# A change to a kernel

A Trainium2 kernel in raw Bass. Each change is traced through the code before it is run; then its result is given, and at the end why.

## The inputs

From the reference program:

~~~python
kernel_name = 'mk_xattn_ffn_d2_seqx_r4_407cd9'
~~~

The reference program's inputs, by name, type and shape:

~~~text
x: float32 [2, 1024, 256]
ctx_1024: float32 [2, 77, 256]
L0_xattn_w_q: float32 [256, 256]
L0_xattn_w_kv: float32 [256, 32]
L0_xattn_w_concat: float32 [256, 256]
L0_ffn_router_w: float32 [8, 256]
L0_ffn_gate_w: float32 [8, 1024, 256]
L0_ffn_up_w: float32 [8, 1024, 256]
L0_ffn_down_w: float32 [8, 256, 1024]
L1_xattn_Wq: float32 [256, 256]
L1_xattn_bq: float32 [256]
L1_xattn_Wk: float32 [256, 256]
L1_xattn_bk: float32 [256]
L1_xattn_Wv: float32 [256, 256]
L1_xattn_bv: float32 [256]
L1_ffn_gate_w: float32 [8, 256]
L1_ffn_w1: float32 [8, 256, 256]
L1_ffn_w2: float32 [8, 256, 256]
L1_ffn_w3: float32 [8, 256, 256]
L1_ffn_w1s: float32 [1, 256, 256]
L1_ffn_w2s: float32 [1, 256, 256]
L1_ffn_w3s: float32 [1, 256, 256]
~~~

## The kernel

This version passes the check below. Parts that the changes do not touch are left out, as marked.

~~~python
import numpy as np
import concourse.bass as bass
from concourse import mybir
from contextlib import ExitStack
P = 128
D = 256
KC = D // P
BATCH, SEQ, NKEY = 2, 1024, 77
NT = BATCH * SEQ // P
GT = 4
NG = NT // GT
GW = GT * P
# ... lines 13 to 20 left out
E = 8
# ... lines 22 to 24 left out
ROWS = NT * P + 2 * P
# ... lines 26 to 30 left out
class Count:
    def __init__(self, sem):
        self.sem, self.base, self.n, self.start = sem, 0, 0, 0
# ... lines 34 to 44 left out
def build_program(nc, A):
# ... lines 46 to 49 left out
    with ctx:
        sem = lambda name: ctx.enter_context(nc.semaphore(name))
# ... lines 52 to 55 left out
        res_d = nc.dram_tensor("res_d", [ROWS, D], f32).ap()
        out_d = A["out"]
        def sb(name, shape, dt=f32, stack=ctx):
            return stack.enter_context(nc.sbuf_tensor(name, shape, dt))
# ... lines 60 to 88 left out
        x_all = sb("x_all", [P, NT, D])
        lg = sb("lg", [P, NT, E])
        mhalf = sb("mhalf", [P, GT])
        def norm_set(n):
            d = {k: sb(f"{k}_{n}", shape, dt) for k, shape, dt in (
                ("st", [P, GT, 6], f32), ("mv", [P, GT, 2], f32), ("rs", [P, GT], f32), ("x", [P, GT, D], f32),
                ("t_hi", [P, KC, GW], f32r), ("t_lo", [P, KC, GW], f32r))}
            d.update({k: sem(f"n{n}_{k}") for k in ("var", "rstd", "xn", "mm", "hi", "lo")})
            return d
        na, nb = norm_set("a"), norm_set("b")
# ... lines 99 to 138 left out
        a_cur = sb("a_cur", [P, GT, D], f32, a0)
# ... lines 140 to 170 left out
        pt1_hi, pt1_lo = sb("pt1_hi", [NKEY, GT, P], f32r, t1), sb("pt1_lo", [NKEY, GT, P], f32r, t1)
        p1 = sb("p1", [P, GT, KP], f32, t1)
        m1 = sb("m1", [P, GT], f32, t1)
        den1 = sb("den1", [P, GT], f32, t1)
        ws_hi, ws_lo = sb("ws_hi", [P, 3, KC, D], f32r, t1), sb("ws_lo", [P, 3, KC, D], f32r, t1)
        sgs = sb("sgs", [P, KC, GW], f32, t1)
        hfs = sb("hfs", [P, KC, GW], f32, t1)
        hs_hi, hs_lo = sb("hs_hi", [P, KC, GW], f32r, t1), sb("hs_lo", [P, KC, GW], f32r, t1)
# ... lines 179 to 181 left out
        ps = ctx.enter_context(nc.psum_tensor("ps", [P, 8, 512], f32))
        x_first, x_in, c_in, w_in0, l1_in, ws_in = sem("x_first"), sem("x_in"), sem("c_in"), sem("w_in0"), sem("l1_in"), sem("ws_in")
        zeros_ok, const_ok = sem("zeros_ok"), sem("const_ok")
        pool_ch, dve_ch = sem("pool_ch"), sem("dve_ch")
        zero_st, pad_st, kv_mm, kv_sb, kv_st, kv_ld, kv_hi, kv_lo = (sem(n) for n in (
            "zero_st", "pad_st", "kv_mm", "kv_sb", "kv_st", "kv_ld", "kv_hi", "kv_lo"))
        ws0_hi, ws0_lo = sem("ws0_hi"), sem("ws0_lo")
        kp_mm, kp_sb, g_mm, g_hs, g_ls, v1_mm, v1_hs, v1_ls = (sem(n) for n in (
            "kp_mm", "kp_sb", "g_mm", "g_hs", "g_ls", "v1_mm", "v1_hs", "v1_ls"))
        q_mm, q_hi, q_lo = sem("q_mm"), sem("q_hi"), sem("q_lo")
        q_cp, s_mm, s_max, pt0_mm, pt1_mm, mt_mm, mt_ok, pt_hs, pt_ls, sh_mm, s_exp, pv_mm, a_ok = (sem(n) for n in (
            "q_cp", "s_mm", "s_max", "pt0_mm", "pt1_mm", "mt_mm", "mt_ok", "pt_hs", "pt_ls", "sh_mm", "s_exp",
            "pv_mm", "a_ok"))
        ac_ok, at_mm, at_hi, at_lo, cc_mm, x1_ok, x1_st, xn_st, xm_st = (sem(n) for n in (
            "ac_ok", "at_mm", "at_hi", "at_lo", "cc_mm", "x1_ok", "x1_st", "xn_st", "xm_st"))
        lg_mm, lg_ok = [sem(f"lg_mm{n}") for n in range(2)], sem("lg_ok")
        def route_sems(n):
# ... lines 199 to 205 stand in the diff
            "sgu_mm", "ss_ok", "shf_ok", "sh_hi", "sh_lo", "sd_mm", "so_ok", "so_st", "wss_hi", "wss_lo"))
        def ffn_sems(n):
            return {k: sem(f"f{n}_{k}") for k in ("idx", "w_hi", "w_lo", "xt_mm", "xt_hi", "xt_lo", "gu_mm",
                                                  "silu", "h_mul", "h_hi", "h_lo", "d_mm", "y_ok", "y_st")}
        f0, f1 = ffn_sems(0), ffn_sems(1)
        w_in = [sem(f"w_in_{b}") for b in range(NB0)]
        x0_in, x1_in = sem("x0_in"), [sem(f"x1_in{p}") for p in range(2)]
        x_sc = [sem(f"x_sc{h}") for h in range(2)]
        wd_hi, wd_lo = sem("wd_hi"), sem("wd_lo")
        passed = sem("passed")
        block = ctx.enter_context(nc.Block())
        def mm(out, w, x, start, stop):
            return nc.tensor.matmul(out, w, x, start=start, stop=stop, skip_group_check=True)
        def mm3(out, pairs):
            for n, (wh, wl, xh, xl) in enumerate(pairs):
                mm(out, wh, xh, n == 0, False)
                mm(out, wh, xl, False, False)
                last = mm(out, wl, xh, False, n == len(pairs) - 1)
            return last
# ... lines 225 to 228 left out
        def group(t, g):
            return t[:, ds(g * GT, GT), :]
        def rows(t, g):
            return t[ds(g * GW, GW), :].rearrange("(t p) d -> p t d", p=P)
# ... lines 233 to 239 left out
        def _(sp):
            for g in range(NG):
                sp.dma_start(x_all[:, g * GT:(g + 1) * GT, :], A["x"][:, g * GT:(g + 1) * GT, :]
# ... lines 243 to 254 left out
            sp.dma_start(res_d[NT * P:ROWS, :].rearrange("(h p) d -> p h d", p=P),
# ... lines 256 to 280 left out
            with sp.Fori(0, NG) as g:
                sp.wait_ge(x1_ok, 2 * g + 2)
                sp.dma_start(rows(res_d, g), group(x_all, g)).then_inc(x1_st, 16)
                sp.wait_ge(nb["xn"], g + 1)
                sp.dma_start(rows(xn_d, g), nb["x"][:, :, :]).then_inc(xn_st, 16)
            sp.wait_ge(r0["eid"], 1)
            def load0(t, first=False):
                e = sp.value_load(eid[0][0:1, ds(t, 1)], min_val=0, max_val=E - 1)
                for b in range(NB0):
                    if not first:
                        sp.wait_ge(f0["w_lo"], (t - 1) * NB0 + b + 1)
                    sp.dma_start(wr[:, b, :], A["w0"][ds(e * (NB0 * P) + b * P, P), :]).then_inc(w_in[b], 16)
            load0(0, True)
            with sp.Fori(1, ST) as t:
                load0(t)
            sp.wait_ge(f0["w_lo"], NB0 * ST)
# ... lines 297 to 305 stand in the diff
                sp.wait_ge(so_ok, 2 * g + 2)
                sp.dma_start(rows(out_d, g), group(x_all, g)).then_inc(so_st, 16)
            sp.wait_ge(r1["eid"], 1)
            def load1(t, p, first=False):
                e = sp.value_load(eid[1][0:1, ds(t, 1)], min_val=0, max_val=E - 1)
                for b, (name, n, lo) in enumerate((("w1gu", WB, f1["w_lo"]), ("w1d", WB // 2, wd_lo))):
                    if not first:
                        sp.wait_ge(lo, t - 1)
                    sp.dma_start(wr[:, 2 * p + b, 0:n], A[name][ds(e * P, P), :]).then_inc(w_in[2 * p + b], 16)
            load1(0, 0, True)
            load1(1, 1, True)
            with sp.Fori(1, ST // 2) as i:
                load1(2 * i, 0)
                load1(2 * i + 1, 1)
            load1(ST - 1, 0)
            for s, v in ((f1["y_st"], 32 * ST), (so_st, 16 * NG), (pad_st, 32), (xm_st, 16 * NG), (xn_st, 16 * NG),
# ... lines 322 to 324 left out
        def _(pool):
            g = nc.gpsimd
            ch = Count(pool_ch)
            def link(ins):
                ins.then_inc(ch.sem, 1)
                pool.wait_ge(ch.sem, ch.up())
# ... lines 331 to 374 left out
            def copy_a(gr):
                g.tensor_copy(a_cur[:, :, :], group(a_all, gr)).then_inc(ac_ok, 1)
            copy_a(0)
            with pool.Fori(1, NG) as gr:
# ... lines 379 to 381 left out
                root(nb, gr - 1)
                ch.leave(NG - 1)
            root(nb, NG - 1)
            s_hi32, s_lo32 = s_hi[:, :, :].bitcast(f32), s_lo[:, :, :].bitcast(f32)
            def weigh_one_hots(n, r):
                for h in range(2):
                    pool.wait_ge(r["place"], h + 1)
                    ts = slice(h * NT // 2, (h + 1) * NT // 2)
                    for c in range(2):
                        for k, val in enumerate((tok1[:, ts], s_hi32[:, c, ts], s_lo32[:, c, ts])[:1 if n == 0 else 3]):
                            ins = g.tensor_tensor(oha[:, c, ts, k, :], oh_a[:, c, ts, :], b_tile(val, SH), ALU.mult)
                    ins.then_inc(r["oha"], 1)
            def indices(idx, dst, src, t):
                g.tensor_copy(dst, src[:, ds(2 * t, 2)]).then_inc(idx.sem, 1)
                pool.wait_ge(idx.sem, idx.up())
# ... lines 397 to 407 left out
            weigh_one_hots(0, r0)
            pool.wait_ge(r0["tab"], 1)
            pool.wait_ge(xn_st, 16 * NG)
# ... lines 411 to 419 left out
            def add0(t, first=False):
# ... lines 421 to 424 left out
                scatter_add(res_d, 0, f0)
# ... lines 426 to 436 left out
            with pool.Fori(0, NG - 2) as gr:
                ch.enter(gr, 2)
                root(nb, NG + gr)
                root(na, NG + gr + 2)
                ch.leave(NG - 2)
            root(nb, 2 * NG - 2)
            root(nb, 2 * NG - 1)
            weigh_one_hots(1, r1)
            pool.wait_ge(r1["tab"], 1)
# ... lines 446 to 478 left out
        def _(act):
# ... lines 480 to 507 left out
            def step(n, u, prev=True, cur=True):
                if prev:
                    act.wait_ge(pt0_mm, n)
                    copy(pt_hi[:, 0:3, :], ps[:, 4, 0:3 * P]).then_inc(pt_hs, 1)
                if cur:
                    act.wait_ge(mt_mm, n + 1)
                    copy(mT[:, u, :], ps[0:UH, 5, 3 * P:4 * P]).then_inc(mt_ok, 1)
                if prev:
                    act.wait_ge(pt1_mm, n)
                    copy(pt_hi[:, 3:5, :], ps[:, 5, 0:2 * P]).then_inc(pt_hs, 1)
                if cur:
# ... lines 519 to 521 left out
            step(0, 0, prev=False)
# ... lines 523 to 526 left out
            step(2 * NT, 0, cur=False)
            def project(g, cur=True, prev=True):
                if cur:
                    for c in range(KC):
                        act.wait_ge(at_mm, KC * g + c + 1)
                        copy(na["t_hi"][:, c, :], ps[:, c, :]).then_inc(at_hi, 1)
                if prev:
                    split_hi(nb, g - 1, 4)
            project(0, prev=False)
            with act.Fori(1, NG) as g:
                project(g)
            project(NG, cur=False)
            def route(r):
                act.wait_ge(r["sub"], 1)
                s.activation(pr[:, :, :], pr[:, :, :], ACT.Exp).then_inc(r["exp"], 1)
            route(r0)
# ... lines 543 to 571 left out
            x_hi(f0, 0)
            tile0(0, first=True)
            with act.Fori(1, ST - 1) as t:
                tile0(t)
            tile0(ST - 1, more=False)
            act.wait_ge(ws_in, 16)
            copy(ws_hi[:, :, :, :], wsr).then_inc(wss_hi, 1)
            def group1(g, a=True, b=True):
                if a:
                    split_hi(na, NG + g, 0)
                    act.wait_ge(l_max, g + 1)
                    for j in range(GT):
                        s.activation(p1[:, j, 0:NKEY], ps[:, 0, j * KP:j * KP + NKEY], ACT.Exp, bias=m1[:, j:j + 1],
                                     scale=D ** -0.5, accum_out=den1[:, j:j + 1]).then_inc(l_exp, 1)
                if b:
                    split_hi(nb, NG + g - 1, 2)
# ... lines 588 to 593 stand in the diff
                        s.activation(sgs[:, c, :], ps[:, 4 + 2 * c, :], ACT.Silu).then_inc(ss_ok, 1)
                    for c in range(KC):
                        act.wait_ge(shf_ok, KC * (g - 1) + c + 1)
                        copy(hs_hi[:, c, :], hfs[:, c, :]).then_inc(sh_hi, 1)
            group1(0, b=False)
# ... lines 599 to 605 stand in the diff
                copy(w_hi[:, 2 * p + b, 0:n], wr[:, 2 * p + b, 0:n]).then_inc((f1["w_hi"], wd_hi)[b], 1)
            def scale1(i, p):
                act.wait_ge(x1_in[p], 32 * (i + 1))
                alone(act)
                s.activation(xr[:, p, 0, :], xr[:, p, 0, :], ACT.Copy, scale=score[:, ds(4 * i + 2 * p, 1)]
                             ).then_inc(x_sc[0], 1)
            def y1(t, p, first=False):
                if not first:
                    act.wait_ge(f1["y_st"], 32 * (t - 1))
                for half in range(2):
                    act.wait_ge(f1["d_mm"], 2 * t + half + 1)
                    copy(ye[:, p, half, :], ps[:, 4 + half, 0:D]).then_inc(f1["y_ok"], 1)
            def tile1(i, p, x1=True, x2=True, x3=True, prev=1):
                t, o = 2 * i + p, 1 - p
                act.wait_ge(f1["gu_mm"], t + 1)
                s.activation(sg[:, p, :], ps[:, 2 * p, :], ACT.Silu).then_inc(f1["silu"], 1)
# ... lines 622 to 627 left out
                if prev:
                    y1(t - 1, o, first=prev == 2)
# ... lines 630 to 641 left out
            tile1(0, 0, prev=0)
            tile1(0, 1, prev=2)
            tile1(1, 0, prev=2)
# ... lines 645 to 653 left out
        def _(dve):
            v = nc.vector
            ch = Count(dve_ch)
            def link(ins):
                ins.then_inc(ch.sem, 1)
                dve.wait_ge(ch.sem, ch.up())
            def sub(o, a, b):
                return v.tensor_tensor(o, a, b, ALU.subtract)
            def statistics(n, src):
                alone(dve)
                for j in range(GT):
                    ins = v.bn_stats(n["st"][:, j, :], src(j))
                link(ins)
                alone(dve)
                for j in range(GT):
                    ins = v.bn_aggr(n["mv"][:, j, :], n["st"][:, j, :])
                ins.then_inc(n["var"], 1)
            def normalise(n, k, src):
                dve.wait_ge(n["rstd"], k + 1)
                for j in range(GT):
                    ins = v.tensor_scalar(n["x"][:, j, :], src(j), n["mv"][:, j, 0:1], n["rs"][:, j:j + 1],
                                          ALU.subtract, ALU.mult)
                ins.then_inc(n["xn"], 1)
            def split_lo(n, k, b0):
                for c in range(KC):
                    dve.wait_ge(n["hi"], KC * k + c + 1)
                    sub(n["t_lo"][:, c, :], ps[:, b0 + c, :], n["t_hi"][:, c, :]).then_inc(n["lo"], 1)
            def tile_of(g):
                return lambda j: x_all[:, ds(g * GT + j, 1), :].rearrange("p a d -> p (a d)")
# ... lines 683 to 691 left out
            sub(wq_lo[:, :, :], wraw[:, :, :], wq_hi[:, :, :]).then_inc(ws0_lo, 1)
            sub(wc_lo[:, :, :], wraw2[:, :, :], wc_hi[:, :, :]).then_inc(ws0_lo, 1)
            sub(rw_lo[:, :, :, :], rw[:, :, :, :], rw_hi[:, :, :, :]).then_inc(ws0_lo, 1)
            def queries(g, more=True):
                if more:
                    statistics(na, tile_of(g + 1))
                split_lo(na, g, 0)
                if more:
                    dve.wait_ge(na["mm"], KC * (g + 1))
                    normalise(na, g + 1, tile_of(g + 1))
                for c in range(KC):
                    dve.wait_ge(q_hi, KC * g + c + 1)
                    sub(q_all[:, 2 * c + 1, ds(g * GW, GW)], ps[:, 2 + c, :], q_all[:, 2 * c, ds(g * GW, GW)]
                        ).then_inc(q_lo, 1)
            dve.wait_ge(x_first, 16)
            statistics(na, tile_of(0))
            normalise(na, 0, tile_of(0))
# ... lines 709 to 715 left out
            sub(k_lo[:, :, :], kraw[:, :, :], k_hi[:, :, :]).then_inc(kv_lo, 1)
            sub(v_lo[:, :, :, :], vraw[:, :, :, :], v_hi[:, :, :, :]).then_inc(kv_lo, 1)
# ... lines 718 to 720 left out
            for c in range(KC):
                dve.wait_ge(g_hs, KC)
                sub(g_lo[:, c, :, 0:NKEY], ps[:, 1 + c, 0:BATCH * NKEY].rearrange("p (b k) -> p b k", b=BATCH),
# ... lines 724 to 728 left out
            for b in range(BATCH):
                sub(vp_lo[:, b, :], ps[0:NKEY, 3 + b, 0:D], vp_hi[:, b, :]).then_inc(v1_ls, 1)
# ... lines 731 to 735 left out
            def step(n, u, i1, prev=True, nxt=True):
                w = 1 - u
                if prev:
                    dve.wait_ge(pt_hs, 2 * n - 1)
                    sub(pt_lo[:, 0:3, :], ps[:, 4, 0:3 * P].rearrange("p (c n) -> p c n", c=3), pt_hi[:, 0:3, :]).then_inc(pt_ls, 1)
                    dve.wait_ge(pt_hs, 2 * n)
                    sub(pt_lo[:, 3:5, :], ps[:, 5, 0:2 * P].rearrange("p (c n) -> p c n", c=2), pt_hi[:, 3:5, :]).then_inc(pt_ls, 1)
                if nxt:
                    top_of(n + 1, w)
                if prev:
# ... lines 746 to 748 left out
                    v.tensor_tensor(a_all[:, ds(i1, 1), w * P:(w + 1) * P].rearrange("p a (h c) -> p (a h) c", c=DH),
                                    o[:, :, 0:DH], rden[:, w, :].rearrange("p (h o) -> p h o", o=1).to_broadcast([P, UH, DH]),
                                    ALU.mult).then_inc(a_ok, 1)
            top_of(0, 0)
            step(0, 0, 0, prev=False)
            step(1, 1, 0)
            with dve.Fori(1, NT - 1) as i:
                ch.enter(i, 2, 1)
                step(2 * i, 0, i - 1)
                step(2 * i + 1, 1, i)
                ch.leave(NT - 2)
            step(2 * NT - 2, 0, NT - 2)
            step(2 * NT - 1, 1, NT - 1, nxt=False)
            step(2 * NT, 0, NT - 1, nxt=False)
            def project(g, cur=True, prev=True, last=True):
                if cur:
# ... lines 765 to 770 stand in the diff
                                  ).then_inc(lg_ok, 1)
                if cur:
                    for h in range(2):
                        dve.wait_ge(cc_mm, 2 * g + h + 1)
# ... lines 775 to 788 stand in the diff
                ch.enter(g, 1, 2)
# ... lines 790 to 797 stand in the diff
                link(v.tensor_reduce(mx[:, :], pr[:, :, :], AX.X, ALU.add))
                link(v.reciprocal(mx[:, :], mx[:, :]))
                link(v.tensor_tensor(pr[:, :, :], pr[:, :, :], b_tile(mx[:, :]), ALU.mult))
                for c in range(2):
                    link(v.tensor_reduce(top[:, c, :], pr[:, :, :], AX.X, ALU.max))
                    link(v.tensor_tensor(key[:, :, :], pr[:, :, :], b_tile(top[:, c, :]), ALU.is_equal))
                    link(v.tensor_tensor(key[:, :, :], key[:, :, :], rank_e[:, :, :], ALU.mult))
                    link(v.tensor_reduce(mx[:, :], key[:, :, :], AX.X, ALU.max))
                    link(v.tensor_tensor(oh[:, c, :, :], key[:, :, :], b_tile(mx[:, :]), ALU.is_equal))
                    if c == 0:
                        link(v.scalar_tensor_tensor(pr[:, :, :], oh[:, 0, :, :], -2.0, pr[:, :, :], ALU.mult, ALU.add))
                v.tensor_tensor(msk[:, :, :], oh[:, 0, :, :], oh[:, 1, :, :], ALU.add).then_inc(r["msk"], 1)
                if n == 0:
                    link(v.tensor_tensor(mx[:, :], top[:, 0, :], top[:, 1, :], ALU.add))
                    link(v.reciprocal(mx[:, :], mx[:, :]))
                    for c in range(2):
                        link(v.tensor_tensor(wts[:, c, :], top[:, c, :], mx[:, :], ALU.mult))
                    link(v.tensor_tensor(key[:, :, :], oh[:, 0, :, :], b_tile(wts[:, 0, :]), ALU.mult))
                    link(v.tensor_tensor(tmp3[:, :, :], oh[:, 1, :, :], b_tile(wts[:, 1, :]), ALU.mult))
                    link(v.tensor_tensor(key[:, :, :], key[:, :, :], tmp3[:, :, :], ALU.add))
                    v.tensor_reduce(wsum[:, :], key[:, :, :].rearrange("p t e -> p e t"), AX.X, ALU.add).then_inc(ws_ok, 1)
# ... lines 819 to 824 stand in the diff
                                          tot[:, :, :].rearrange("p e t -> p (e t)"), 0.0, ALU.mult, ALU.add))
                link(v.tensor_reduce(n_e[:, :], tot[:, :, :], AX.X, ALU.add))
                link(v.tensor_tensor(cmp_k[:, :, :], b_tile(n_e[:, :]), step_k[:, :, :], ALU.is_gt))
                link(v.tensor_reduce(c_e[:, :], cmp_k[:, :, :], AX.X, ALU.add))
                link(v.tensor_tensor_scan(cb_e[:, :], ones[:, 0:E], c_e[:, :], 0.0, ALU.mult, ALU.add))
                link(sub(d_e[:, :], cb_e[:, :], c_e[:, :]))
                link(v.scalar_tensor_tensor(d_e[:, :], d_e[:, :], float(FT),
                                            cum[:, :, NT - 1:NT].rearrange("p e o -> p (e o)"), ALU.mult, ALU.subtract))
                link(v.tensor_tensor(d_e[:, :], d_e[:, :], n_e[:, :], ALU.add))
                link(sub(cum[:, :, :], cum[:, :, :], tot[:, :, :]))
                link(v.tensor_tensor(cum[:, :, :], cum[:, :, :], b_tile(d_e[:, :], NT), ALU.add))
                link(v.tensor_tensor(slot[:, :, :], ps[:, 0, 0:P].rearrange("p (t e) -> p t e", e=E),
                                     cum[:, :, :].rearrange("p e t -> p t e"), ALU.add))
                for c in range(2):
                    link(v.tensor_tensor(key[:, :, :], oh[:, c, :, :], slot[:, :, :], ALU.mult))
                    link(v.tensor_reduce(slot2[:, c, :], key[:, :, :], AX.X, ALU.add))
# ... lines 841 to 845 left out
                for h in range(2):
# ... lines 847 to 850 left out
                    ins.then_inc(r["place"], 1)
                link(v.tensor_tensor(cmp_t[:, :, :], tile_t[:, :, :], b_row(cb_e[:, 0:E - 1], ST + 1), ALU.is_ge))
                link(v.tensor_reduce(eid_f[:, :], cmp_t[:, :, :], AX.X, ALU.add))
                v.tensor_copy(eid[n][:, :], eid_f[0:1, :]).then_inc(r["eid"], 1)
                for h in range(2):
                    ts = slice(h * NT // 2, (h + 1) * NT // 2)
                    for c in range(2):
                        v.tensor_tensor(ohb[:, c, ts, :], b_row(iota_p[:, :], NT // 2), b_tile(sb_f[:, c, ts], P),
                                        ALU.is_equal).then_inc(r["ohb"], 1)
                if n == 0:
                    dve.wait_ge(ws_mm, 1)
                    link(v.tensor_scalar(d_e[:, :], n_e[:, :], 1.0, None, ALU.max))
                    link(v.reciprocal(d_e[:, :], d_e[:, :]))
                    link(v.tensor_tensor(mw_e[:, :], ps[:, 1, 0:E], d_e[:, :], ALU.mult))
                    link(v.tensor_tensor(cmp_m[:, :, :], iota_m[:, :, :], b_tile(eid_f[:, :]), ALU.is_equal))
# ... lines 866 to 871 stand in the diff
                link(v.tensor_scalar(gat_f[:, :], inv[:, 0, :], -1.0, 0.0, ALU.add, ALU.max))
                link(v.tensor_copy(gat[n][:, :], gat_f[:, :]))
                link(v.tensor_scalar(inv[:, 0, :], inv[:, 0, :], 0.0, None, ALU.is_equal))
                link(v.tensor_tensor(inv[:, 0, :], inv[:, 0, :], pad_row[:, :, :].rearrange("p t h -> p (t h)"), ALU.mult))
                if n == 1:
                    link(v.tensor_tensor(score[:, :], inv[:, 1, :], inv[:, 2, :], ALU.add))
# ... lines 878 to 884 stand in the diff
            def x_lo(f, t, p=0):
                dve.wait_ge(f["xt_hi"], t + 1)
                sub(xe_lo[:, p, :, :].rearrange("p c n -> p (c n)"), ps[:, 6 + p, :],
                    xe_hi[:, p, :, :].rearrange("p c n -> p (c n)")).then_inc(f["xt_lo"], 1)
            def tile0(t, more=True):
                for q in range(G0):
                    dve.wait_ge(f0["silu"], G0 * t + q + 1)
                    v.tensor_tensor(hf[:, q % 2, :], ps[:, 2 + q % 2, :], sg[:, q % 2, :], ALU.mult).then_inc(f0["h_mul"], 1)
                    if more and q < G0 - 1:
                        w0_lo(t + 1, q)
                    dve.wait_ge(f0["h_hi"], G0 * t + q + 1)
                    sub(h_lo[:, q, :, :].rearrange("p c n -> p (c n)"), hf[:, q % 2, :],
                        h_hi[:, q, :, :].rearrange("p c n -> p (c n)")).then_inc(f0["h_lo"], 1)
                if more:
                    w0_lo(t + 1, G0 - 1)
                    x_lo(f0, t + 1)
                    w0_lo(t + 1, G0)
                    w0_lo(t + 1, G0 + 1)
            for b in range(NB0):
                w0_lo(0, b)
            x_lo(f0, 0)
            with dve.Fori(0, ST - 1) as t:
                tile0(t)
# ... lines 908 to 913 stand in the diff
                    statistics(nb, tile_of(g - 1))
# ... lines 915 to 921 stand in the diff
                        dve.wait_ge(xm_st, 16 * (g - 1))
                    normalise(nb, NG + g - 1, tile_of(g - 1))
                if d:
                    for h in range(2):
                        dve.wait_ge(sd_mm, 2 * (g - 2) + h + 1)
                        x2t = x_all[:, ds((g - 2) * GT + 2 * h, 2), :]
                        v.tensor_tensor(x2t, ps[:, 4 + h, :].rearrange("p (t d) -> p t d", t=2), x2t, ALU.add
                                        ).then_inc(so_ok, 1)
                if a:
                    dve.wait_ge(l_mm, g + 1)
                    link(v.tensor_reduce(m1[:, :], ps[:, 0, 0:GT * KP].rearrange("p (t k) -> p t k", k=KP)[:, :, 0:NKEY],
                                         AX.X, ALU.max))
                    v.tensor_scalar(m1[:, :], m1[:, :], -(D ** -0.5), None, ALU.mult).then_inc(l_max, 1)
                if b:
                    split_lo(nb, NG + g - 1, 2)
                if a:
                    dve.wait_ge(l_exp, GT * (g + 1))
                    dve.wait_ge(p1_hs, g + 1)
                    sub(pt1_lo[:, :, :].rearrange("p c n -> p (c n)"), ps[0:NKEY, 1, :],
                        pt1_hi[:, :, :].rearrange("p c n -> p (c n)")).then_inc(p1_ls, 1)
# ... lines 942 to 967 stand in the diff
            group1(1, d=False)
            with dve.Fori(2, NG - 1) as g:
                ch.enter(g, 4, 2)
                group1(g)
# ... lines 972 to 980 stand in the diff
                                ALU.mult).then_inc(x_sc[1], 1)
            def w1_lo(t, p, b):
                dve.wait_ge((f1["w_hi"], wd_hi)[b], t + 1)
                n = WB if b == 0 else WB // 2
                sub(w_lo[:, 2 * p + b, 0:n], wr[:, 2 * p + b, 0:n], w_hi[:, 2 * p + b, 0:n]
                    ).then_inc((f1["w_lo"], wd_lo)[b], 1)
            def tile1(i, p, x1=True, x2=True, x3=True):
                t, o = 2 * i + p, 1 - p
                dve.wait_ge(f1["silu"], t + 1)
                v.tensor_tensor(hf[:, p, :], ps[:, 2 * p + 1, :], sg[:, p, :], ALU.mult).then_inc(f1["h_mul"], 1)
                if x2:
                    x_lo(f1, t + 2, p)
                dve.wait_ge(f1["h_hi"], t + 1)
                sub(h_lo[:, p, :, :].rearrange("p c n -> p (c n)"), hf[:, p, :],
                    h_hi[:, p, :, :].rearrange("p c n -> p (c n)")).then_inc(f1["h_lo"], 1)
# ... lines 996 to 1016 left out
        def _(pe):
            T = nc.tensor
            def transpose_group(n, k, b0):
                pe.wait_ge(n["xn"], k + 1)
                for c in range(KC):
                    for j in range(GT):
# ... lines 1023 to 1072 left out
            def step(n, u, i1, i2, prev=True, cur=True, nxt=True):
                w = 1 - u
                if prev:
# ... lines 1076 to 1082 left out
                if cur:
# ... lines 1084 to 1087 left out
                if cur:
# ... lines 1089 to 1092 left out
                if prev:
# ... lines 1094 to 1108 left out
            step(0, 0, 0, 0, prev=False)
# ... lines 1110 to 1115 left out
            step(2 * NT, 0, NT - 1, NT - 1, cur=False, nxt=False)
            def logits(L, n, k, bank_):
                pe.wait_ge(n["lo"], KC * (k + 1))
                for j in range(GT):
                    ins = mm3(ps[:, bank_, j * E:(j + 1) * E],
                              [(n["t_hi"][:, c, j * P:(j + 1) * P], n["t_lo"][:, c, j * P:(j + 1) * P],
                                rw_hi[:, L, c, :], rw_lo[:, L, c, :]) for c in range(KC)])
                ins.then_inc(lg_mm[L], 1)
            def project(g, cur=True, prev=True, last=True):
                if cur:
                    pe.wait_ge(ac_ok, g + 1)
                    for c in range(KC):
                        for j in range(GT):
                            ins = T.transpose(ps[:, c, j * P:(j + 1) * P], a_cur[:, j, c * P:(c + 1) * P], ident[:, :])
                        ins.then_inc(at_mm, 1)
                if last:
                    logits(0, nb, g - 2, 6)
                if cur:
                    pe.wait_ge(at_lo, KC * (g + 1))
                    for j in range(GT):
                        ins = mm3(ps[:, 2 + j // 2, (j % 2) * D:(j % 2 + 1) * D],
                                  [(na["t_hi"][:, c, j * P:(j + 1) * P], na["t_lo"][:, c, j * P:(j + 1) * P],
                                    wc_hi[:, c, :], wc_lo[:, c, :]) for c in range(KC)])
                        if j % 2:
                            ins.then_inc(cc_mm, 1)
                if prev:
                    transpose_group(nb, g - 1, 4)
            pe.wait_ge(a_ok, 2 * NT)
            project(0, prev=False, last=False)
            project(1, last=False)
            with pe.Fori(2, NG) as g:
# ... lines 1147 to 1153 stand in the diff
                mm(ps[:, 0, P:2 * P], onesb[:, :], m2, True, True).then_inc(r["mm"], 1)
# ... lines 1155 to 1160 stand in the diff
                        pe.wait_ge(r["oha"], 1 + 2 * t // NT)
                    for c in range(2):
                        ins = mm(ps[:, 2, 0:parts * SH], ohb[:, c, t, :],
# ... lines 1164 to 1170 stand in the diff
                        ins = T.transpose(ps[:, 6 + p, c * FT + half * P:c * FT + (half + 1) * P],
                                          xr[:, p, half, c * P:(c + 1) * P], ident[:, :])
                ins.then_inc(f["xt_mm"], 1)
            def transpose0(t):
                pe.wait_ge(x0_in, 32 * (t + 1))
                transpose_x(f0, 0)
            def gate_up(wb, bg, bu, p):
                for which, bk_ in ((0, bg), (1, bu)):
                    for j in range(2):
                        cols = [slice(c * 512 + which * 256 + j * P, c * 512 + which * 256 + (j + 1) * P) for c in range(KC)]
                        ins = mm3(ps[:, bk_, j * FT:(j + 1) * FT],
                                  [(w_hi[:, wb, cols[c]], w_lo[:, wb, cols[c]], xe_hi[:, p, c, :], xe_lo[:, p, c, :])
                                   for c in range(KC)])
                return ins
            def down(k, half, wb, start, stop, row=None):
                q, j = k // 2 if row is None else row, k % 2
# ... lines 1187 to 1216 left out
            def group1(g, a=True, b=True, d=True):
                bt = g // (NG // BATCH)
                thi, tlo = na["t_hi"], na["t_lo"]
                def shared(c):
                    for which in range(2):
                        ins = mm3(ps[:, 4 + 2 * c + which, :],
                                  [(ws_hi[:, which, k, c * P:(c + 1) * P], ws_lo[:, which, k, c * P:(c + 1) * P],
                                    nb["t_hi"][:, k, :], nb["t_lo"][:, k, :]) for k in range(KC)])
                    ins.then_inc(sgu_mm, 1)
                def scores():
                    pe.wait_ge(na["lo"], KC * (NG + g + 1))
                    for j in range(GT):
# ... lines 1229 to 1237 left out
                def shared_down():
                    pe.wait_ge(sh_lo, KC * (g - 1))
                    for j in range(GT):
                        ins = mm3(ps[:, 4 + j // 2, (j % 2) * D:(j % 2 + 1) * D],
                                  [(hs_hi[:, c, j * P:(j + 1) * P], hs_lo[:, c, j * P:(j + 1) * P],
# ... lines 1243 to 1245 left out
                if a:
                    if b:
                        pe.wait_ge(x3_ok, GT * g)
                    transpose_group(na, NG + g, 0)
                if d:
                    shared_down()
                if a:
                    scores()
                if b:
                    if d:
                        pe.wait_ge(lg_ok, NG + g - 1)
                    transpose_group(nb, NG + g - 1, 2)
                if a:
                    pe.wait_ge(l_exp, GT * (g + 1))
                    for j in range(GT):
                        ins = T.transpose(ps[0:NKEY, 1, j * P:(j + 1) * P], p1[:, j, 0:NKEY], ident[:, :])
# ... lines 1262 to 1267 stand in the diff
                if a:
                    pe.wait_ge(p1_ls, g + 1)
                    for j in range(GT):
                        out = ps[:, j // 2, (j % 2) * D:(j % 2 + 1) * D]
                        vh = vp_hi[:, ds(bt, 1), :].rearrange("p a n -> p (a n)")
                        vl = vp_lo[:, ds(bt, 1), :].rearrange("p a n -> p (a n)")
                        mm(out, pt1_hi[:, j, :], vh, True, False)
                        mm(out, pt1_hi[:, j, :], vl, False, False)
# ... lines 1276 to 1290 stand in the diff
                transpose_x(f1, p)
            def down1(t, p, first=False):
                pe.wait_ge(f1["h_lo"], t + 1)
                pe.wait_ge(wd_lo, t + 1)
                if not first:
                    pe.wait_ge(f1["y_ok"], 2 * t)
                for half in range(2):
                    for k in range(2):
                        ins = down(k, half, 2 * p + 1, k == 0, k == 1, row=p)
                    ins.then_inc(f1["d_mm"], 1)
            def tile1(t, p, start=False, more=True):
                pe.wait_ge(f1["xt_lo"], t + 1)
                pe.wait_ge(f1["w_lo"], t + 1)
                if not start:
                    pe.wait_ge(f1["h_mul"], t - 1)
# ... lines 1306 to 1325 left out
def kernel(**inputs):
# ... lines 1327 to 1331 left out
    def parts(w):
# ... lines 1333 to 1340 left out
    arrays = {
        "x": a["x"].reshape(NT, P, D).transpose(1, 0, 2),
        "ctxT": parts(a["ctx_1024"].reshape(BATCH * NKEY, D).T),
        "wkv": parts(a["L0_xattn_w_kv"]),
        "wq": parts(a["L0_xattn_w_q"]),
        "wc": parts(a["L0_xattn_w_concat"]),
        "rw": _np.stack([parts(a["L0_ffn_router_w"].T), parts(a["L1_ffn_gate_w"].T)], axis=1),
        "w1k": parts(a["L1_xattn_Wk"]),
        "w1qT": parts(a["L1_xattn_Wq"].T),
        "w1v": parts(a["L1_xattn_Wv"]),
# ... lines 1351 to 1356 left out
        "ws": _np.stack([parts(a["L1_ffn_w1s"][0]), parts(a["L1_ffn_w3s"][0]), parts(a["L1_ffn_w2s"][0])], axis=1),
# ... lines 1358 to 1366 left out
~~~

## The check

Each version is built for the chip and then run in the instruction-level simulator with its race detector on. The run must end, and the outputs must be finite and agree with the reference within bounds. A version can fail by a data race, a semaphore race, a deadlock, NaN or inf, wrong values, a read of memory that it has not written, or a refusal by the build. The simulator fills memory that was never written with NaN and refuses most reads of bytes that still belong to an earlier tile.

## Change 1, to the kernel above

~~~diff
--- before.py
+++ after.py
@@ -199,7 +199,7 @@
             return {k: sem(f"r{n}_{k}") for k in ("sub", "exp", "msk", "mm", "place", "ohb", "oha", "inv", "eid", "tab")}
         r0, r1 = route_sems(0), route_sems(1)
         ws_ok, ws_mm = sem("ws_ok"), sem("ws_mm")
-        x2_in = sem("x2_in")
+        x2_in = [sem(f"x2_in{n}") for n in range(3)]
         l_mm, l_max, l_exp, p1_mm, p1_hs, p1_ls, o1_mm, x3_ok = (sem(n) for n in (
             "l_mm", "l_max", "l_exp", "p1_mm", "p1_hs", "p1_ls", "o1_mm", "x3_ok"))
         sgu_mm, ss_ok, shf_ok, sh_hi, sh_lo, sd_mm, so_ok, so_st, wss_hi, wss_lo = (sem(n) for n in (
@@ -297,9 +297,7 @@
             sp.dma_start(wsr, A["ws"]).then_inc(ws_in, 16)
             sp.wait_ge(f0["y_st"], 32 * ST)
             for g in range(NG):
-                if g:
-                    sp.wait_ge(x2_in, 16 * g)
-                sp.dma_start(group(x_all, g), rows(res_d, g)).then_inc(x2_in, 16)
+                sp.dma_start(group(x_all, g), rows(res_d, g)).then_inc(x2_in[min(g, 2)], 16)
             with sp.Fori(0, NG) as g:
                 sp.wait_ge(nb["xn"], NG + g + 1)
                 sp.dma_start(rows(xm_d, g), nb["x"][:, :, :]).then_inc(xm_st, 16)
@@ -588,6 +586,8 @@
                 if a:
                     act.wait_ge(p1_mm, g + 1)
                     copy(pt1_hi[:, :, :].rearrange("p c n -> p (c n)"), ps[0:NKEY, 1, :]).then_inc(p1_hs, 1)
+                if not a:
+                    route(r1)
                 if b:
                     for c in range(KC):
                         act.wait_ge(sgu_mm, KC * (g - 1) + c + 1)
@@ -599,7 +599,6 @@
             with act.Fori(1, NG) as g:
                 group1(g)
             group1(NG, a=False)
-            route(r1)
             def w1_hi(i, p, b):
                 act.wait_ge(w_in[2 * p + b], 16 * (ST + i + 1))
                 n = WB if b == 0 else WB // 2
@@ -765,6 +764,12 @@
                     for c in range(KC):
                         dve.wait_ge(at_hi, KC * g + c + 1)
                         sub(na["t_lo"][:, c, :], ps[:, c, :], na["t_hi"][:, c, :]).then_inc(at_lo, 1)
+                if prev:
+                    dve.wait_ge(x1_ok, 2 * g)
+                    statistics(nb, tile_of(g - 1))
+                    if last:
+                        dve.wait_ge(xn_st, 16 * (g - 1))
+                    normalise(nb, g - 1, tile_of(g - 1))
                 if last:
                     dve.wait_ge(lg_mm[0], g - 1)
                     v.tensor_copy(group(lg, g - 2), ps[:, 6, 0:GT * E].rearrange("p (t e) -> p t e", e=E)
@@ -775,14 +780,8 @@
                         x2t = x_all[:, ds(g * GT + 2 * h, 2), :]
                         v.tensor_tensor(x2t, ps[:, 2 + h, :].rearrange("p (t d) -> p t d", t=2), x2t, ALU.add
                                         ).then_inc(x1_ok, 1)
-                    dve.wait_ge(x1_ok, 2 * g + 2)
-                    statistics(nb, tile_of(g))
                 if prev:
                     split_lo(nb, g - 1, 4)
-                if cur:
-                    if prev:
-                        dve.wait_ge(xn_st, 16 * g)
-                    normalise(nb, g, tile_of(g))
             project(0, prev=False, last=False)
             project(1, last=False)
             with dve.Fori(2, NG) as g:
@@ -790,8 +789,10 @@
                 project(g)
                 ch.leave(NG - 2)
             project(NG, cur=False)
-            project(NG + 1, cur=False, prev=False)
-            def route(n, r):
+            dve.wait_ge(lg_mm[0], NG)
+            v.tensor_copy(lg[:, (NG - 1) * GT:NG * GT, :], ps[:, 6, 0:GT * E].rearrange("p (t e) -> p t e", e=E)
+                          ).then_inc(lg_ok, 1)
+            def choose(n, r):
                 link(v.tensor_reduce(mx[:, :], lg[:, :, :], AX.X, ALU.max))
                 sub(pr[:, :, :], lg[:, :, :], b_tile(mx[:, :])).then_inc(r["sub"], 1)
                 dve.wait_ge(r["exp"], 1)
@@ -819,6 +820,7 @@
                 else:
                     link(v.tensor_copy(s_hi[:, :, :], top[:, :, :]))
                     link(sub(s_lo[:, :, :], top[:, :, :], s_hi[:, :, :]))
+            def place(n, r):
                 dve.wait_ge(r["mm"], 1)
                 link(v.tensor_copy(tot[:, :, :], ps[:, 0, P:2 * P].rearrange("p (t e) -> p e t", e=E)))
                 link(v.tensor_tensor_scan(cum[:, :, :].rearrange("p e t -> p (e t)"), ones[:, :],
@@ -866,6 +868,7 @@
                     link(v.tensor_tensor(cmp_m[:, :, :], cmp_m[:, :, :],
                                          mw_e[:, :].rearrange("p (o e) -> p o e", o=1).to_broadcast([P, ST + 1, E]), ALU.mult))
                     link(v.tensor_reduce(mw_t[:, :], cmp_m[:, :, :], AX.X, ALU.add))
+            def tables(n, r):
                 parts = 1 if n == 0 else 3
                 dve.wait_ge(r["inv"], 1)
                 link(v.tensor_copy(inv[:, 0:parts, :], ps[:, 2, 0:parts * SH].rearrange("p (k a) -> p k a", k=parts)))
@@ -878,7 +881,9 @@
                 link(v.tensor_tensor(gat_f[:, :], gat_f[:, :], inv[:, 0, :], ALU.add))
                 v.tensor_copy(sca[n][:, :], gat_f[:, :]).then_inc(r["tab"], 1)
             dve.wait_ge(lg_ok, NG)
-            route(0, r0)
+            choose(0, r0)
+            place(0, r0)
+            tables(0, r0)
             def w0_lo(t, b):
                 dve.wait_ge(f0["w_hi"], NB0 * t + b + 1)
                 sub(w_lo[:, b, :], wr[:, b, :], w_hi[:, b, :]).then_inc(f0["w_lo"], 1)
@@ -908,6 +913,13 @@
             tile0(ST - 1, more=False)
             dve.wait_ge(wss_hi, 1)
             sub(ws_lo[:, :, :, :], wsr, ws_hi[:, :, :, :]).then_inc(wss_lo, 1)
+            def gated(g, i):
+                dve.wait_ge(ss_ok, KC * (g - 1) + i + 1)
+                v.tensor_tensor(hfs[:, i, :], ps[:, 5 + 2 * i, :], sgs[:, i, :], ALU.mult).then_inc(shf_ok, 1)
+            def split_gated(g):
+                for i in range(KC):
+                    dve.wait_ge(sh_hi, KC * (g - 1) + i + 1)
+                    sub(hs_lo[:, i, :], hfs[:, i, :], hs_hi[:, i, :]).then_inc(sh_lo, 1)
             def group1(g, a=True, b=True, c=True, d=True):
                 if b:
                     dve.wait_ge(x3_ok, GT * g)
@@ -915,7 +927,7 @@
                 if a:
                     split_lo(na, NG + g, 0)
                 if c:
-                    dve.wait_ge(x2_in, 16 * g + 32)
+                    dve.wait_ge(x2_in[2] if b else x2_in[1], 16 * (NG - 2) if b else 16)
                     statistics(na, tile_of(g + 1))
                 if b:
                     if d:
@@ -942,26 +954,22 @@
                     link(v.reciprocal(den1[:, :], den1[:, :]))
                 if c:
                     normalise(na, NG + g + 1, tile_of(g + 1))
-                def gated(i):
-                    dve.wait_ge(ss_ok, KC * (g - 1) + i + 1)
-                    v.tensor_tensor(hfs[:, i, :], ps[:, 5 + 2 * i, :], sgs[:, i, :], ALU.mult).then_inc(shf_ok, 1)
-                if b:
-                    gated(0)
+                if b and a:
+                    gated(g, 0)
                 if a:
                     for j in range(GT):
                         dve.wait_ge(o1_mm, GT * g + 2 * (j // 2) + 2)
                         xt = tile_of(g)(j)
                         v.scalar_tensor_tensor(xt, ps[:, j // 2, (j % 2) * D:(j % 2 + 1) * D], den1[:, j:j + 1], xt,
                                                ALU.mult, ALU.add).then_inc(x3_ok, 1)
+                if b and a:
+                    gated(g, 1)
+                    split_gated(g)
                 if b:
-                    gated(1)
-                    for i in range(KC):
-                        dve.wait_ge(sh_hi, KC * (g - 1) + i + 1)
-                        sub(hs_lo[:, i, :], hfs[:, i, :], hs_hi[:, i, :]).then_inc(sh_lo, 1)
                     dve.wait_ge(lg_mm[1], g)
                     v.tensor_copy(group(lg, g - 1), ps[:, 2, 0:GT * E].rearrange("p (t e) -> p t e", e=E)
                                   ).then_inc(lg_ok, 1)
-            dve.wait_ge(x2_in, 16)
+            dve.wait_ge(x2_in[0], 16)
             statistics(na, tile_of(0))
             normalise(na, NG, tile_of(0))
             group1(0, b=False, d=False)
@@ -972,9 +980,14 @@
                 ch.leave(NG - 3)
             group1(NG - 1, c=False)
             group1(NG, a=False, c=False)
+            dve.wait_ge(lg_ok, 2 * NG)
+            choose(1, r1)
+            gated(NG, 0)
+            gated(NG, 1)
+            split_gated(NG)
+            place(1, r1)
             group1(NG + 1, a=False, b=False, c=False)
-            dve.wait_ge(lg_ok, 2 * NG)
-            route(1, r1)
+            tables(1, r1)
             def scale1(i, p):
                 dve.wait_ge(x1_in[p], 32 * (i + 1))
                 v.tensor_scalar(xr[:, p, 1, :], xr[:, p, 1, :], score[:, ds(4 * i + 2 * p + 1, 1)], None,
@@ -1147,7 +1160,7 @@
                 project(g)
             project(NG, cur=False)
             project(NG + 1, cur=False, prev=False)
-            def route(n, r, parts):
+            def count(n, r):
                 pe.wait_ge(r["msk"], 1)
                 m2 = msk[:, :, :].rearrange("p t e -> p (t e)")
                 mm(ps[:, 0, 0:P], upperb[:, :], m2, True, True)
@@ -1155,6 +1168,7 @@
                 if n == 0:
                     pe.wait_ge(ws_ok, 1)
                     mm(ps[:, 1, 0:E], ones[:, :], wsum[:, :], True, True).then_inc(ws_mm, 1)
+            def invert(r, parts):
                 for t in range(NT):
                     if t % (NT // 2) == 0:
                         pe.wait_ge(r["ohb"], 2 + 4 * t // NT)
@@ -1164,7 +1178,8 @@
                                  oha[:, c, t, 0:parts, :].rearrange("p k a -> p (k a)"),
                                  t == 0 and c == 0, t == NT - 1 and c == 1)
                 ins.then_inc(r["inv"], 1)
-            route(0, r0, 1)
+            count(0, r0)
+            invert(r0, 1)
             def transpose_x(f, p):
                 for c in range(KC):
                     for half in range(2):
@@ -1262,6 +1277,8 @@
                     ins.then_inc(p1_mm, 1)
                 if b:
                     pe.wait_ge(nb["lo"], KC * (NG + g))
+                    if not a:
+                        logits(1, nb, NG + g - 1, 2)
                     if d:
                         pe.wait_ge(so_ok, 2 * (g - 1))
                     shared(0)
@@ -1276,15 +1293,16 @@
                         mm(out, pt1_lo[:, j, :], vh, False, True).then_inc(o1_mm, 1)
                 if b:
                     shared(1)
-                    logits(1, nb, NG + g - 1, 2)
+                    if a:
+                        logits(1, nb, NG + g - 1, 2)
             group1(0, b=False, d=False)
             group1(1, d=False)
             with pe.Fori(2, NG) as g:
                 group1(g)
             group1(NG, a=False)
+            count(1, r1)
             group1(NG + 1, a=False, b=False)
-            pe.wait_ge(so_ok, 2 * NG)
-            route(1, r1, 3)
+            invert(r1, 3)
             def transpose1(t, p):
                 for h in range(2):
                     pe.wait_ge(x_sc[h], t + 1)
~~~

### Trace

1. Hunks in order, with NT=16, NG=4, GT=4, KC=2.
 - `x2_in` becomes three semaphores.
 - SP: the chained x2 loads lose their waits and use `x2_in[min(g, 2)]`.
 - ACT: `route(r1)` moves into `group1(NG, a=False)`, before the Silu.
 - DVE `project`: statistics and normalise of nb move from g to g-1, placed after the `at_lo` subs.
 - DVE tail: the last logits copy is written out, and `route` splits into `choose`, `place`, `tables`.
 - DVE `group1`: new x2 wait; `gated`/`split_gated` leave the a=False call and follow `choose(1, r1)`; `place(1)` precedes `group1(NG+1)`.
 - PE: `route` splits into `count` and `invert`; logits move before `shared(0)` when a is False; the wait `so_ok, 2 * NG` goes.

2. x2 loads. x2_in[0] ends at 16, x2_in[1] at 16, x2_in[2] at 32. DVE waits [0]≥16 for tile group 0. `group1(0, b=False)` waits [1]≥16 for group 1. `group1(1)` and loop trip g=2 wait [2]≥`16*(NG-2)`=32. Could 32 be met while one of the two loads is unfinished? Each posts 16 in total, so 32 needs every engine of both. The DMA page of the Trainium skill warns about partial counts from transfers sharing a semaphore; only the full sum is awaited. Destinations are disjoint groups. The SP's `f0["y_st"], 32 * ST` wait still stands before all four loads.

3. DVE `project`, data for nb. Trip 0 adds into x_all, x1_ok=2. Trip 1 waits `x1_ok, 2 * g`=2, then statistics of group 0, then normalise k=0 with no store wait; nothing is stored yet. Trip 2 waits x1_ok 4 and xn_st 16 before k=1 overwrites nb["x"]. Trip 4 (cur=False) waits x1_ok 8 and xn_st 48, k=3. These match SP, which stores once per `nb["xn"], g + 1`. PE also reads nb["x"]: normalise k=g-1 follows `split_lo(nb, g-2, 4)`, whose `hi` waits stand behind the transposes of g-2. All four groups are normalised once. The link count per loop trip remains one, as `ch.enter(g, 1, 2)` says.

4. Cycle in `project`? In trip 1 DVE needs at_hi 3 and 4, hence PE transposes, hence `ac_ok` 2. Pool gives that through the copy for group 1; its place is in unprinted lines before `root(nb, gr - 1)`. Pool's root(nb,0) then waits for the var that DVE issues in trip 1 after its subs. PE's cc matmuls need only at_lo; its transpose_group comes last and needs xn 1. Trip 2: copy 2 follows root 0, whose var came in trip 1. On the printed lines, with that copy ahead of root, the chain moves.

5. Banks 2 and 3 in `project`. DVE's x1 adds of trip g-1 read them; PE's cc matmuls of trip g rewrite them after `at_lo, KC*(g+1)`. Formerly DVE waited x1_ok in between. Now only later DVE subs carry the signal. Does a later DVE completion cover an earlier DVE read? The PSUM page calls the VectorE queue strict FIFO, and the VectorE page describes one in-order pipe whose missing guarantee is a read of a just-written result. This is a read, not a consumed write. The kernel before the change already rests on this: in `project(NG, cur=False)` the DVE copy from bank 6 is followed directly by `split_lo(nb, 3, 4)`, and PE's last logits overwrite bank 6 on nb["lo"] 8 alone, and that version passes. The read-after-write on x_all, which does need a wait, has `dve.wait_ge(x1_ok, 2 * g)`.

6. The logits tail: lg_mm[0] reaches 4 from PE's project(2), (3), (4), (5); DVE copies 0, 1, 2 in its trips 2, 3, 4 and group 3 explicitly. lg_ok = 4 and `lg_ok, NG` is met. The three parts for n=0 run in the old order, and PE `count(0)`, `invert(r0, 1)` likewise.

7. Last shared group. PE `group1(4, a=False)`: shared_down on sh_lo 6, which `split_gated(3)` gave inside DVE group1(3), where a and b are true. It then waits lg_ok 7, given by group1(3), transposes to banks 2 and 3, waits nb["lo"] 16, and runs logits into bank 2. ACT and DVE have finished both reads of bank 2 by nb["lo"] 16. Then so_ok 6, given by DVE's d part ahead of split_lo, and shared(0) and shared(1) fill banks 4 to 7.

8. The three-way handshake. DVE copies logits (lg_mm[1]=4), lg_ok=8, `choose(1)` sets sub. ACT, past split_hi, waits sub, exponentiates and gives exp. DVE proceeds to msk and then `gated(4, 0)`, waiting ss_ok 7. ACT's Silu comes after route, waiting sgu_mm 7 and 8, which PE gave before `count`. Then shf_ok, sh_hi, sh_lo 7 and 8. PE `count(1)` needs only msk. `place(1)` needs r1 mm from count. PE's group1(5) needs sh_lo 8; DVE's group1(5) waits sd_mm 7 and 8. PE `invert` needs ohb and oha; pool gives oha after place; `tables` waits inv. No engine waits behind its own later work.

9. PSUM in that span. `count(1)` writes bank 0, while ACT reads 4 and 6 and DVE 5 and 7. Bank 0's last readers were the x3 adds of group 3; `x3_ok` 16 is awaited by DVE before normalising nb, hence before msk. The final shared_down writes 4 and 5 after sh_lo 8, which follows both Silus and both gated reads. DVE `place` reads bank 0 then. `invert` writes bank 2 after ohb, later than the lg copy.

10. The removed `so_ok, 2 * NG` on PE. What did it hold? Banks 4 and 5, next written by `down1`, which waits f1["h_lo"] 1. That comes from DVE tile1, behind group1(5) and `tables`. Bank 6 transposes wait x_sc[1], also DVE after tables. Bank 0 and bank 2 reuse by gate_up sits behind xt_lo. Each has a later DVE signal.

11. SBUF in the tail. hs_hi is rewritten by ACT only after sgu_mm 7, issued after shared_down of the previous group; hfs and hs_lo follow the same chain. `choose` and `place` write pr, key, oh, msk, top, ohb, last read for route 0. Does any share bytes with hs_hi, hs_lo, hfs or sgs, live until the last shared_down? Those allocation lines are left out; no overlap is visible. wr is reloaded only after r1["eid"], behind wss_lo on DVE.

12. Operands: no new instruction type; the moved ones keep their engines and memories. Names: `choose`, `place`, `tables`, `count`, `invert`, `gated` are all defined before use, and ACT's `route` precedes group1. A final wait on `x2_in` in the unprinted list cannot be checked.

13. Weighing: no printed line gives a cycle, short count or open conflict. The riskiest new access is PE's rewrite of banks 2 and 3 after the x1 adds, closed by the `at_lo` wait on later DVE subs; next is possible aliasing of the route buffers. The forecast is a pass.

Verdict before the run: it passes the check (chance of passing: 83 in 100).

### Result

The version passed the check.

## Why change 1 passed

A near version deadlocked:

~~~text
DeadlockException: Deadlock detected!
simulate(): machine quiescent with 71 timeline(s) still parked — deadlock:
  core 0 I-1351: parked on SemWait { wait: SyncWait { sync_type: semaphore, id: 203, ant_name: Some("shf_ok"), wait_mode: sem_ge_imm, wait_value: Some(7), wait_reg: None }, receive_overhead_ns: 8 }
  core 0 I-2552: parked on SemWait { wait: SyncWait { sync_type: semaphore, id: 179, ant_name: Some("r1_exp"), wait_mode: sem_ge_imm, wait_value: Some(1), wait_reg: None }, receive_overhead_ns: 7 }
[cut]
~~~

From that version to this one:

~~~diff
--- before.py
+++ after.py
@@ -587,4 +587,6 @@
                     act.wait_ge(p1_mm, g + 1)
                     copy(pt1_hi[:, :, :].rearrange("p c n -> p (c n)"), ps[0:NKEY, 1, :]).then_inc(p1_hs, 1)
+                if not a:
+                    route(r1)
                 if b:
                     for c in range(KC):
@@ -598,5 +600,4 @@
                 group1(g)
             group1(NG, a=False)
-            route(r1)
             def w1_hi(i, p, b):
                 act.wait_ge(w_in[2 * p + b], 16 * (ST + i + 1))
~~~

The easiest place to break is the crossed order of ACT and DVE around the last shared group. DVE now runs `choose(1, r1)` first. It increments `r1_sub`, then stops at `dve.wait_ge(r["exp"], 1)`. Only after that come `gated(NG, 0)` and `gated(NG, 1)`, which give `shf_ok` 7 and 8.

ACT must therefore issue the router's Exp before it waits for `shf_ok` 7. The lines `if not a:` / `route(r1)` do this, placed ahead of the Silu loop and the `shf_ok` loop. Exp needs only `r1_sub`. PE runs the last logits before `shared(0)` when `a` is False, which lets `lg_mm[1]` reach 4 sooner. This move does not remove the cycle: on the printed lines, neither `shared(0)` nor `shared(1)` of that call waits for the gated products of group NG, so `lg_ok` 8 does not depend on them in either order.

In the near version `route(r1)` stands after `group1(NG, a=False)`. ACT reaches `act.wait_ge(shf_ok, KC * (g - 1) + c + 1)` with g=4, c=0, so 2·3+0+1 = 7. That matches the message's wait on `shf_ok` 7. The other printed wait, `r1_exp` 1, is DVE's in `choose`. Each engine's missing increment lies behind the other's wait. The message names no engines; the code assigns these two. The rule comes from the code: each engine's stream runs in order, so an increment placed behind a wait cannot release it.

On a chip. No chip run of this version is shown, and a pass in the simulator leaves that open.

The trace in hindsight. The forecast was right, and step 8 decided it: it follows `sub`, `exp`, msk, `gated(4, 0)`, Silu and `shf_ok` in both engines' orders. Its values recount: `ss_ok` 7, `sgu_mm` 7 and 8, `sh_lo` 8, `sd_mm` 7 and 8. Step 13 calls the rewrite of banks 2 and 3 the riskiest access; the near run shows that the position of `route(r1)` was at least as critical, and step 8 had closed it.

Step 4 rested on the unprinted place of Pool's copy, step 11 on unprinted allocations, and step 12 on an unprinted wait list. The pass settles these doubts for the simulator only, as it does step 5's bank reuse carried by later DVE subs.

To carry over. When work moved on one engine puts a two-way handshake before increments that another engine awaits, write out both engines' wait and increment orders. Check that the partner gives its half of the handshake before it waits for the delayed increments.
